# A change to a kernel

A Trainium2 kernel in Tile for eight cores. Each change is traced through the code before it is run; then its result is given, and at the end why.

## The inputs

From the reference program:

~~~python
kernel_name = 'mk_recurrent_d1_jaxref_r8_38261d'
~~~

The reference program's inputs, by name, type and shape, before any split over the cores:

~~~text
L0_attn_x: bfloat16 [16, 256, 128]
L0_attn_W_el: bfloat16 [128, 24]
L0_attn_b_el: bfloat16 [24]
L0_attn_W_le: bfloat16 [24, 128]
L0_attn_b_le: bfloat16 [128]
L0_ffn_router_w: bfloat16 [64, 128]
L0_ffn_e_bias: bfloat16 [64]
L0_ffn_Wg: bfloat16 [64, 128, 64]
L0_ffn_Wu: bfloat16 [64, 128, 64]
L0_ffn_Wd: bfloat16 [64, 64, 128]
L0_ffn_SWg: bfloat16 [128, 128]
L0_ffn_SWu: bfloat16 [128, 128]
L0_ffn_SWd: bfloat16 [128, 128]
~~~

## The kernel

This version passes the check below.

~~~python
import ml_dtypes
import numpy as np
import concourse.bass as bass
import concourse.tile as tile
from concourse import mybir
from concourse.libnrt import PhysicalAddress, get_dma_mask_from_physical, logical_to_physical_core_id
F32 = mybir.dt.float32
BF16 = mybir.dt.bfloat16
ACTF = mybir.ActivationFunctionType
ALU = mybir.AluOpType
AX = mybir.AxisListType
T = 512
NCH = 4
NH = 2
TH = T // NH
NB = 4
EB = 64 // NB
Q = 128 // EB
JJ = 64 // Q
_A = np.array([[1, 1, 1, 0, 1, 1, 1, 0, 0, 0, 1, 1], [1, 1, 0, 1, 1, 1, 0, 0, 0, 1, 1, 0], [1, 0, 1, 1, 1, 0, 0, 0, 1, 1, 0, 1], [0, 1, 1, 1, 0, 0, 0, 1, 1, 0, 1, 1], [0, 0, 0, 0, 1, 1, 1, 1, 1, 1, 1, 1], [1, 1, 1, 1, 0, 0, 0, 0, 0, 0, 0, 0], [0, 0, 0, 0, 1, 1, 1, 1, 0, 0, 0, 0], [1, 1, 0, 0, 1, 1, 0, 0, 1, 1, 0, 0], [1, 0, 1, 0, 1, 0, 1, 0, 1, 0, 1, 0], [0, 1, 0, 1, 0, 1, 0, 1, 0, 1, 0, 1], [1, 0, 0, 1, 1, 0, 0, 1, 1, 0, 0, 1], [0, 1, 1, 0, 0, 1, 1, 0, 0, 1, 1, 0]], dtype=np.float32)
def input_shard_spec():
    return {"L0_attn_x": (("core_a", "core_b", "hbm"), None, None)}
def _constants():
    n = np.arange(128)
    rows = []
    weight = []
    kk = []
    for k in range(65):
        rows.append(np.cos(2 * np.pi * k * n / 128))
        weight.append(0.0 if k == 0 else 1.0 if k == 64 else 2.0)
        kk.append(k / 128)
    for k in range(1, 64):
        rows.append(np.sin(2 * np.pi * k * n / 128))
        weight.append(2.0)
        kk.append(k / 128)
    basis = np.stack(rows)
    scaled = -basis * (np.array(weight) / 128)[:, None]
    ka = np.array(kk) + 1e-8
    c1 = np.stack([1 + 0.5 * ka, -1 - 0.1 * ka**2], 1)
    c2 = np.stack([ka - np.pi, np.pi / 2 + ka], 1)
    sgn = np.tile(np.array([[0.2, -0.2]]), (128, 1))
    scs = np.array([2, 4, 8, 16, 32])
    lx = np.log(scs.astype(np.float64))
    den = 5 * np.sum(lx * lx) - np.sum(lx) ** 2
    ws = -(5 * lx - np.sum(lx)) / den
    k1 = np.arange(1024).reshape(128, 8) + 1
    dl = np.where(k1 > 1, np.log(k1) - np.log(np.maximum(k1 - 1, 1)), 0.0)
    wk = ws[None, :, None] * dl[:, None, :]
    parts = dict(
        kvals=k1,
        wk=wk.reshape(128, 40),
        c1=c1,
        c2=c2,
        sgn=sgn,
        basis=basis,
        scaled=scaled,
    )
    off, o = {}, 0
    for k, v in parts.items():
        off[k] = (o, v.shape[1])
        o += v.shape[1]
    cm = np.concatenate(list(parts.values()), 1).astype(np.float32)
    ht = np.zeros((128, 12))
    ht[:24, :12] = np.concatenate([_A.T, np.eye(12)], axis=1).T
    rep = np.zeros((128, 64, Q))
    rep[np.arange(64), np.arange(64), :] = 1.0
    cb = np.concatenate([ht, rep.reshape(128, -1)], 1).astype(ml_dtypes.bfloat16)
    return cm, off, cb
class Kernel:
    def __init__(self, tc, ins, outs):
        self.tc, self.ins, self.out = tc, ins, outs[0]
        nc = self.nc = tc.nc
        self.V, self.S, self.G, self.PE = nc.vector, nc.scalar, nc.gpsimd, nc.tensor
    def run(self):
        tc = self.tc
        with (
            tc.tile_pool(name="const", bufs=1) as self.cp,
            tc.tile_pool(name="rot", bufs=6) as self.rp,
            tc.psum_pool(name="ps", bufs=1) as self.pp,
            tc.psum_pool(name="pgu", bufs=5) as self.pgu,
            tc.psum_pool(name="pa", bufs=1) as self.pa,
        ):
            every = self.every = self.cp.tile([128, NH, 8, TH], BF16, name="every")
            dall = self.dall = self.cp.tile([128, 8, 1], F32, name="dall")
            self.V.memset(every[:], 0.0)
            with tc.collective(replica_groups=[list(range(8))], shared_outs=[every[:], dall[:]], sems=NH + 1) as cc:
                self.cc = cc
                self.load()
                with tc.manual_schedule(engines={mybir.EngineType.PE, mybir.EngineType.DVE, mybir.EngineType.Activation, mybir.EngineType.Pool}):
                    self.norm()
                    self.experts()
                self.store()
    def sb(self, shape, dt, name):
        return self.cp.tile(shape, dt, name=name)
    def ps(self, shape, dt, name):
        return self.pp.tile(shape, dt, name=name, tag="ps")
    def gu(self, shape, dt, name):
        return self.pgu.tile(shape, dt, name=name, tag="gu")
    def K(self, name, p=128):
        o, w = self.co[name]
        return self.cst[:p, o : o + w]
    def load(self):
        nc, ins, G, S = self.nc, self.ins, self.G, self.S
        x = ins["L0_attn_x"]
        cm, self.co, cb = _constants()
        idn = nc.inline_tensor(np.eye(128).astype(ml_dtypes.bfloat16), "idn")
        cmain = nc.inline_tensor(cm, "cmain")
        cbf = nc.inline_tensor(cb, "cbf")
        sb = self.sb
        self.ident = sb([128, 128], BF16, "ident")
        self.x8 = sb([8, 128], BF16, "x8")
        self.rw = sb([64, 128], BF16, "rw")
        self.xs = sb([128, NCH, 128], BF16, "xs")
        self.cst = sb([128, cm.shape[1]], F32, "cst")
        self.bf = sb([128, cb.shape[1]], BF16, "bf")
        self.wel = sb([128, 24], F32, "wel")
        self.nbel = sb([128, 24], F32, "nbel")
        self.ebias = sb([128, 64], F32, "ebias")
        self.wle = sb([25, 128], BF16, "wle")
        self.wg = [sb([128, EB, 64], BF16, f"wg{b}") for b in range(NB)]
        self.wu = [sb([128, EB, 64], BF16, f"wu{b}") for b in range(NB)]
        self.wd = [sb([128, JJ, 128], BF16, f"wd{b}") for b in range(NB)]
        self.swg = sb([128, 128], BF16, "swg")
        self.swu = sb([128, 128], BF16, "swu")
        self.swd = sb([128, 128], BF16, "swd")
        def lw(q, b, k):
            es = slice(b * EB, (b + 1) * EB)
            if k == "d":
                q.dma_start(out=self.wd[b][:], in_=ins["L0_ffn_Wd"][es].rearrange("e (q j) h -> (e q) j h", q=Q))
            else:
                t, n = (self.wg, "L0_ffn_Wg") if k == "g" else (self.wu, "L0_ffn_Wu")
                q.dma_start(out=t[b][:], in_=ins[n][es].rearrange("e h i -> h e i"))
        q, a = nc.sync, nc.scalar
        xflat = x[:, :, :].rearrange("b s h -> (b s) h")
        q.dma_start(out=self.xs[:], in_=xflat.rearrange("(p c) h -> p c h", c=NCH))
        a.dma_start(out=self.ident[:], in_=idn[:, :])
        a.dma_start(out=self.rw[:], in_=ins["L0_ffn_router_w"][:, :])
        G.dma_start(out=self.x8[:], in_=x[0, 0:8, :])
        G.dma_start(out=self.ebias[:], in_=ins["L0_ffn_e_bias"][:].unsqueeze(0).to_broadcast([128, 64]))
        G.dma_start(out=self.wel[:], in_=ins["L0_attn_W_el"][:, :])
        G.dma_start(out=self.nbel[:], in_=ins["L0_attn_b_el"][:].unsqueeze(0).to_broadcast([128, 24]))
        lw(q, 0, "g")
        q.dma_start(out=self.swg[:], in_=ins["L0_ffn_SWg"][:, :])
        q.dma_start(out=self.swu[:], in_=ins["L0_ffn_SWu"][:, :])
        lw(q, 0, "u")
        q.dma_start(out=self.cst[:], in_=cmain[:, :])
        q.dma_start(out=self.bf[:], in_=cbf[:, :])
        q.dma_start(out=self.swd[:], in_=ins["L0_ffn_SWd"][:, :])
        lw(q, 0, "d")
        for k in "gud":
            lw(q, 1, k)
        q.dma_start(out=self.wle[0:24, :], in_=ins["L0_attn_W_le"][:, :])
        q.dma_start(out=self.wle[24:25, :], in_=ins["L0_attn_b_le"][:].unsqueeze(0))
        for b in (2, 3):
            for k in "gud":
                lw(q, b, k)
    def split3(self, E, src, out, tmp):
        E.tensor_copy(out[0], src)
        E.tensor_tensor(tmp, src, out[0], ALU.subtract)
        E.tensor_copy(out[1], tmp)
        E.tensor_tensor(out[2], tmp, out[1], ALU.subtract)
    def norm(self):
        V, S, G, PE, sb, ps = self.V, self.S, self.G, self.PE, self.sb, self.gu
        xs, ident = self.xs, self.ident
        bits = self.bits = sb([128, NCH, 25], BF16, "bits")
        G.memset(bits[:], 1.0)
        ones = sb([128, 128], BF16, "ones16")
        V.memset(ones[:], 1.0)
        self.onesf = sb([128, 128], F32, "onesf")
        G.memset(self.onesf[:], 1.0)
        st = sb([128, NCH, 6], F32, "st")
        mv = sb([128, NCH, 2], F32, "mv")
        rs = self.rs = sb([128, NCH], F32, "rs")
        st8 = sb([8, 6], F32, "st8")
        mv8 = sb([8, 2], F32, "mv8")
        rs8 = sb([8, 2], F32, "rs8")
        V.memset(rs8[:], -0.5)
        acc8 = sb([8, 5], F32, "acc8")
        cnt8 = sb([8, 5], F32, "cnt8")
        V.memset(acc8[:], 0.0)
        V.memset(cnt8[:], 0.0)
        ebh = self.ebh = sb([128, 64], F32, "ebh")
        G.tensor_scalar(ebh[:], self.ebias[:], 0.5, None, ALU.add)
        G.tensor_scalar(self.nbel[:], self.nbel[:], -1.0, None, ALU.mult)
        S.preload_act_table(ACTF.Sqrt)
        pxt = ps([128, NCH, 128], BF16, "pxt")
        xt = self.xt = sb([128, NCH, 128], BF16, "xt")
        for c in range(NCH):
            PE.transpose(pxt[:, c, :], xs[:, c, :], ident[:])
        for c in range(NCH):
            V.bn_stats(st[:, c, :], xs[:, c, :])
        for c in range(NCH):
            V.bn_aggr(mv[:, c, :], st[:, c, :])
        prw = ps([128, 64], BF16, "prw")
        PE.transpose(prw[:], self.rw[:], ident[0:64, 0:64])
        rwt = sb([128, 64], BF16, "rwt")
        S.copy(rwt[:], prw[:])
        S.copy(xt[:], pxt[:])
        pws = ps([128, 64], F32, "pws")
        PE.matmul(pws[:], lhsT=ones[:], rhs=rwt[:], start=True, stop=True)
        nws = sb([128, 64], F32, "nws")
        V.tensor_scalar(rs[:], mv[:, :, 1], 1e-5, None, ALU.add)
        S.activation(rs[:], rs[:], ACTF.Sqrt)
        S.preload_act_table(ACTF.Silu)
        V.bn_stats(st8[:], self.x8[:])
        V.tensor_scalar(nws[:], pws[:], -1.0, None, ALU.mult)
        V.bn_aggr(mv8[:], st8[:])
        G.tensor_scalar(mv8[:, 1:2], mv8[:, 1:2], 1e-5, None, ALU.add)
        G.tensor_tensor(rs8[:, 0:1], mv8[:, 1:2], rs8[:, 1:2], ALU.pow)
        plg = ps([128, NCH, 64], F32, "plg")
        for c in range(NCH):
            PE.matmul(plg[:, c, :], lhsT=xt[:, c, :], rhs=rwt[:], start=True, stop=True)
        lg = sb([128, NCH, 64], F32, "lg")
        def logit(c):
            V.scalar_tensor_tensor(lg[:, c, :], nws[:], mv[:, c, 0:1], plg[:, c, :], ALU.mult, ALU.add)
        logit(0)
        V.reciprocal(rs[:], rs[:])
        logit(1)
        xn = sb([128, NCH, 128], BF16, "xn")
        pxb = ps([128, T], BF16, "pxb")
        rsh = sb([128, NCH], F32, "rsh")
        th = self.th = sb([128, NCH, 64], F32, "th")
        V.tensor_scalar(rsh[:], rs[:], 0.5, None, ALU.mult)
        for c in range(NCH):
            if c > 1:
                logit(c)
            S.activation(th[:, c, :], lg[:, c, :], ACTF.Tanh, scale=rsh[:, c : c + 1])
            V.tensor_scalar(xn[:, c, :], xs[:, c, :], mv[:, c, 0:1], rs[:, c : c + 1], ALU.subtract, ALU.mult)
            PE.transpose(pxb[:, c * 128 : (c + 1) * 128], xn[:, c, :], ident[:])
        sc = self.sc = sb([128, NCH, 64], F32, "sc")
        S.activation(sc[:], th[:], ACTF.Copy, scale=0.5, bias=0.5)
        xb = self.xb = sb([128, T], BF16, "xb")
        V.tensor_copy(xb[:], pxb[:])
        xn8 = self.xn8 = sb([8, 128], F32, "xn8")
        V.tensor_scalar(xn8[:], self.x8[:], mv8[:, 0:1], rs8[:, 0:1], ALU.subtract, ALU.mult)
        self.acc8, self.cnt8 = acc8, cnt8
        self.box = [(1, 4), (1, 16), (1, 64), (2, 128), (8, 128)]
        self.junk = [sb([8, 128], F32, f"junk{k}") for k in range(5)]
    def route(self, fill):
        V, S, G, PE, sb, ps = self.V, self.S, self.G, self.PE, self.sb, self.gu
        th = self.th
        sc = self.sc
        sfc = sb([128, NCH, 8, 8], F32, "sfc")
        V.scalar_tensor_tensor(sfc[:].rearrange("p c g k -> p c (g k)"), th[:], 0.5, self.ebh[:].unsqueeze(1).to_broadcast([128, NCH, 64]), ALU.mult, ALU.add)
        fill()
        a = sfc[:].rearrange("p c g k -> p (c g) k")
        NG = NCH * 8
        h1 = sb([128, NG, 4], F32, "h1")
        l1 = sb([128, NG, 4], F32, "l1")
        V.tensor_tensor(h1[:], a[:, :, 0:4], a[:, :, 4:8], ALU.max)
        V.tensor_tensor(l1[:], a[:, :, 0:4], a[:, :, 4:8], ALU.min)
        fill()
        h2 = sb([128, NG, 2], F32, "h2")
        m2 = sb([128, NG, 2], F32, "m2")
        l2 = sb([128, NG, 2], F32, "l2")
        V.tensor_tensor(h2[:], h1[:, :, 0:2], h1[:, :, 2:4], ALU.max)
        V.tensor_tensor(m2[:], h1[:, :, 0:2], h1[:, :, 2:4], ALU.min)
        V.tensor_tensor(l2[:], l1[:, :, 0:2], l1[:, :, 2:4], ALU.max)
        fill()
        V.tensor_tensor(l2[:], l2[:], m2[:], ALU.max)
        fill()
        h3 = sb([128, NG, 1], F32, "h3")
        m3 = sb([128, NG, 1], F32, "m3")
        l3 = sb([128, NG, 1], F32, "l3")
        V.tensor_tensor(h3[:], h2[:, :, 0:1], h2[:, :, 1:2], ALU.max)
        V.tensor_tensor(m3[:], h2[:, :, 0:1], h2[:, :, 1:2], ALU.min)
        V.tensor_tensor(l3[:], l2[:, :, 0:1], l2[:, :, 1:2], ALU.max)
        fill()
        V.tensor_tensor(l3[:], l3[:], m3[:], ALU.max)
        fill()
        gs = sb([128, NCH, 8], F32, "gs")
        V.tensor_tensor(gs[:].rearrange("p c (g o) -> p (c g) o", o=1), h3[:], l3[:], ALU.add)
        fill()
        g8 = sb([128, NCH, 8], F32, "g8")
        for c in range(NCH):
            V.max(g8[:, c, :], gs[:, c, :])
        fill()
        V.memset(g8[:, :, 4:8], 3e38)
        fill()
        gr = sb([128, NCH, 8], F32, "gr")
        for c in range(NCH):
            V.match_replace(gr[:, c, :], g8[:, c, :], gs[:, c, :], -1e30)
        fill()
        mk = sb([128, NCH, 64], F32, "mk")
        V.scalar_tensor_tensor(
            mk[:].rearrange("p c (g k) -> p (c g) k", k=8),
            gr[:].rearrange("p c (g o) -> p (c g) o", o=1).to_broadcast([128, NG, 8]),
            -1e30, a, ALU.is_equal, ALU.mult,
        )
        fill()
        e8 = sb([128, NCH, 8], F32, "e8")
        rp = sb([128, NCH, 64], F32, "rp")
        ws = sb([128, NCH, 64], F32, "ws")
        sm = sb([128, NCH], F32, "sm")
        cf = sb([128, NCH, 64], BF16, "cf")
        for c in range(NCH):
            V.max(e8[:, c, :], mk[:, c, :])
        for c in range(NCH):
            V.match_replace(rp[:, c, :], e8[:, c, :], mk[:, c, :], -1e30)
        for c in range(NCH):
            V.scalar_tensor_tensor(ws[:, c, :], rp[:, c, :], -1e30, sc[:, c, :], ALU.is_equal, ALU.mult, accum_out=sm[:, c : c + 1])
        fill()
        V.tensor_scalar(sm[:], sm[:], 1e-20, 0.4, ALU.add, ALU.mult)
        fill()
        V.reciprocal(sm[:], sm[:])
        fill()
        V.tensor_tensor(cf[:], ws[:], sm[:].unsqueeze(2).to_broadcast([128, NCH, 64]), ALU.mult)
        self.cf = cf
        c64 = sb([64, T], BF16, "c64")
        yield
        pct = self.pctile
        V.tensor_copy(c64[:], pct[:])
        yield
        self.ct = []
        for b in range(NB):
            pcr = ps([128, T], F32, "pcr")
            PE.matmul(pcr[:], lhsT=self.bf[0:64, 12 + b * 128 : 140 + b * 128], rhs=c64[:], start=True, stop=True)
            t = sb([128, T], BF16, f"ct{b}")
            if b == 0:
                V.tensor_copy(t[:], pcr[:])
            else:
                S.copy(t[:], pcr[:])
            self.ct.append(t)
            yield
    def pct(self):
        pct = self.pctile = self.gu([64, T], BF16, "pct")
        for c in range(NCH):
            self.PE.transpose(pct[:, c * 128 : (c + 1) * 128], self.cf[:, c, :], self.ident[:])
    def prefix(self):
        V, PE, sb, ps = self.V, self.PE, self.sb, self.ps
        for s, (n, w) in enumerate(self.box):
            V.scalar_tensor_tensor(
                self.junk[s][0:n, 0:w], self.xn8[0:n, 0:w], 4.0 ** -(s + 1), self.onesf[0:n, 0:w], ALU.mult, ALU.mult,
                accum_out=self.acc8[0:n, s : s + 1],
            )
            yield
    def steps(self):
        V, S, G, PE, sb, ps, K = self.V, self.S, self.G, self.PE, self.sb, self.ps, self.K
        xn8, ident, bf, cc = self.xn8, self.ident, self.bf, self.cc
        pmean = ps([8, 5], F32, "pmean")
        PE.matmul(pmean[:], lhsT=self.onesf[0:8, 0:8], rhs=self.acc8[:], start=True, stop=True)
        yield 10
        mean8 = sb([8, 5], F32, "mean8")
        V.tensor_copy(mean8[:], pmean[:])
        for s, (n, w) in enumerate(self.box):
            V.scalar_tensor_tensor(
                self.junk[s][0:n, 0:w], xn8[0:n, 0:w], mean8[0:n, s : s + 1], self.onesf[0:n, 0:w], ALU.is_gt, ALU.mult,
                accum_out=self.cnt8[0:n, s : s + 1],
            )
            if s == 3:
                yield 11
        yield 12
        pcnt = ps([128, 5], F32, "pcnt")
        PE.matmul(pcnt[:], lhsT=self.onesf[0:8, :], rhs=self.cnt8[:], start=True, stop=True)
        yield 13
        cge = sb([128, 5, 8], F32, "cge")
        V.tensor_tensor(cge[:], pcnt[:].unsqueeze(2).to_broadcast([128, 5, 8]), K("kvals").unsqueeze(1).to_broadcast([128, 5, 8]), ALU.is_ge)
        dpart = sb([128, 1], F32, "dpart")
        junk2 = sb([128, 40], F32, "junk2")
        V.scalar_tensor_tensor(
            junk2[:], cge[:].rearrange("p s k -> p (s k)"), 1.0, K("wk"), ALU.mult, ALU.mult, accum_out=dpart[:],
        )
        yield 14
        pd = ps([128, 1], F32, "pd")
        PE.matmul(pd[:], lhsT=self.onesf[:], rhs=dpart[:], start=True, stop=True)
        yield 15
        Dm = sb([128, 1], F32, "Dm")
        V.tensor_scalar(Dm[:], pd[:], 1.0, 2.0, ALU.max, ALU.min)
        inc = cc.remote_dma_broadcast_einops(self.dall[:], Dm[:], remote_sem=cc.sems[NH], repeat="R p f -> S p R f")
        yield 18
        cc.wait_inc(cc.sems[NH], inc, acquire=[self.dall[:]])
        yield 19
        D = self.dall[:, 0, :]
        ar = sb([128, 2], F32, "ar")
        V.scalar_tensor_tensor(ar[:], K("sgn"), D, K("c1"), ALU.mult, ALU.add)
        V.scalar_tensor_tensor(ar[:], ar[:], D, K("c2"), ALU.mult, ALU.add)
        sn = sb([128, 2], F32, "sn")
        S.activation(sn[:], ar[:], ACTF.Sin)
        yield 20
        R = sb([128, 1], F32, "R")
        V.tensor_tensor(R[:], sn[:, 0:1], sn[:, 1:2], ALU.mult)
        br = sb([128, 128], F32, "br")
        V.tensor_scalar(br[:], K("scaled"), R[:], None, ALU.mult)
        yield 21
        pC = ps([128, 128], F32, "pC")
        PE.matmul(pC[:], lhsT=br[:], rhs=K("basis"), start=True, stop=True)
        yield 22
        Cf = sb([128, 128], F32, "Cf")
        Cb = sb([128, 128], BF16, "Cb")
        S.copy(Cf[:], pC[:])
        S.copy(Cb[:], pC[:])
        yield 23
        pM = ps([128, 24], F32, "pM")
        PE.matmul(pM[:], lhsT=Cf[:], rhs=self.wel[:], start=True, stop=True)
        yield 24
        M = sb([128, 24], F32, "M")
        M3 = sb([128, 3, 24], BF16, "M3")
        mt = sb([128, 24], F32, "mt")
        S.copy(M[:], pM[:])
        self.split3(G, M[:], [M3[:, k, :] for k in range(3)], mt[:])
        yield 25
        plat = ps([128, NCH, 24], F32, "plat")
        for c in range(NCH):
            for k in range(3):
                PE.matmul(plat[:, c, :], lhsT=self.xt[:, c, :], rhs=M3[:, k, :], start=k == 0, stop=k == 2)
        yield 26
        bits = self.bits
        for c in range(NCH):
            V.scalar_tensor_tensor(bits[:, c, 0:24], plat[:, c, :], self.rs[:, c : c + 1], self.nbel[:], ALU.mult, ALU.is_gt)
        yield 27
        pb = ps([24, T], BF16, "pb")
        for c in range(NCH):
            PE.transpose(pb[:, c * 128 : (c + 1) * 128], bits[:, c, 0:24], ident[:])
        bt = sb([24, T], BF16, "bt")
        S.copy(bt[:], pb[:])
        yield 28
        psyn = ps([128, NCH, 12], F32, "psyn")
        for c in range(NCH):
            PE.matmul(psyn[:, c, :], lhsT=bt[:, c * 128 : (c + 1) * 128], rhs=bf[0:24, 0:12], start=True, stop=True)
        yield 28
        syn = sb([128, NCH, 12], F32, "syn")
        V.tensor_scalar(syn[:], psyn[:], 0.5, None, ALU.is_gt)
        wt = sb([128, NCH], F32, "wt")
        V.tensor_reduce(wt[:], syn[:], AX.X, ALU.add)
        fix = sb([128, NCH, 12], BF16, "fix")
        V.scalar_tensor_tensor(fix[:], wt[:].unsqueeze(2).to_broadcast([128, NCH, 12]), 3.5, syn[:], ALU.is_lt, ALU.mult)
        V.tensor_tensor(bits[:, :, 0:12], bits[:, :, 0:12], fix[:], ALU.not_equal)
        yield 29
        pb2 = ps([25, T], BF16, "pb2")
        for c in range(NCH):
            PE.transpose(pb2[:, c * 128 : (c + 1) * 128], bits[:, c, :], ident[:])
        bt2 = sb([25, T], BF16, "bt2")
        S.copy(bt2[:], pb2[:])
        yield 30
        pss = ps([128, T], F32, "pss")
        PE.matmul(pss[:], lhsT=Cb[:], rhs=self.xb[:], start=True, stop=False)
        PE.matmul(pss[:], lhsT=self.wle[:], rhs=bt2[:], start=False, stop=True)
        sT = self.sT = sb([128, T], BF16, "sT")
        S.copy(sT[:], pss[:])
        yield 100
    def experts(self):
        V, S, G, PE, sb, rp = self.V, self.S, self.G, self.PE, self.sb, self.rp
        acc = [self.pa.tile([128, TH], F32, name=f"acc{h}", tag=f"acc{h}") for h in range(NH)]
        units = [("s", 0, None)]
        units += [(b, j, None) for b in (0, 1) for j in range(JJ)]
        units += [(b, j, hf) for hf in range(NH) for b in (2, 3) for j in range(0, JJ, 2)]
        n = len(units)
        nd = [0] * NH
        total = 1 + NB * JJ
        early = 8
        sT, uT, tT, hT = {}, {}, {}, {}
        def gate(i):
            b, j, hf = units[i]
            g = self.gu([128, 512], F32, "g")
            up = self.gu([128, 512], F32, "u")
            for w, sw, o in ((self.wg, self.swg, g), (self.wu, self.swu, up)):
                if b == "s":
                    PE.matmul(o[:], lhsT=sw[:], rhs=self.xb[:], start=True, stop=True)
                    continue
                v = w[b][:].rearrange("h e (q j) -> h (e q) j", j=JJ)
                if hf is None:
                    PE.matmul(o[:], lhsT=v[:, :, j], rhs=self.xb[:], start=True, stop=True)
                else:
                    for k in range(2):
                        PE.matmul(o[:, k * TH : (k + 1) * TH], lhsT=v[:, :, j + k], rhs=self.xb[:, hf * TH : (hf + 1) * TH], start=True, stop=True)
            s = rp.tile([128, 512], BF16, name="s", tag="s", bufs=10)
            S.activation(s[:], g[:], ACTF.Silu)
            if i < 11 or i % 2:
                uc = rp.tile([128, 512], BF16, name="uc", tag="uc", bufs=10)
                S.copy(uc[:], up[:])
                up = uc
            sT[i], uT[i] = s, up
        def prod(E, i):
            t = rp.tile([128, 512], BF16, name="t", tag="t", bufs=14)
            E.tensor_tensor(t[:], uT[i][:], sT[i][:], ALU.mult)
            tT[i] = t
        def coef(E, i):
            b, j, hf = units[i]
            t = tT[i]
            if b == "s":
                hT[i] = t
                return
            h = rp.tile([128, 512], BF16, name="h", tag="h", bufs=12)
            if hf is None:
                E.tensor_tensor(h[:], t[:], self.ct[b][:], ALU.mult)
            else:
                E.tensor_tensor(
                    h[:].rearrange("p (k t) -> p k t", k=2), t[:].rearrange("p (k t) -> p k t", k=2),
                    self.ct[b][:, hf * TH : (hf + 1) * TH].unsqueeze(1).to_broadcast([128, 2, TH]), ALU.mult,
                )
            hT[i] = h
        def down(i):
            b, j, hf = units[i]
            for k in range(2):
                a = k if hf is None else hf
                w = self.swd[:] if b == "s" else self.wd[b][:, j if hf is None else j + k, :]
                nd[a] += 1
                PE.matmul(acc[a][:], lhsT=w, rhs=hT[i][:, k * TH : (k + 1) * TH], start=nd[a] == 1, stop=nd[a] == total)
        pre = self.prefix()
        route = self.route(lambda: next(pre, None))
        def warm():
            PE.matmul(acc[0][:], lhsT=self.ident[:], rhs=self.xb[:, 0:TH], start=True, stop=True)
        for i in range(4):
            gate(i)
            prod(G, i)
            warm()
        next(route)
        for i in range(4, early):
            gate(i)
            if i < 6:
                prod(G, i)
            warm()
        self.pct()
        prod(V, 6)
        next(route)
        steps = self.steps()
        at = next(steps)
        pool_h = [i for i in range(1, 31) if i % 8 in (0, 2, 3, 5, 6)]
        dve_h = [i for i in range(1, n) if i not in pool_h]
        ndown = 0
        coef(V, 0)
        for i in range(early, n + 4):
            if i < n:
                gate(i)
            if i in (8, 9, 11, 13):
                next(route)
            if i == early:
                prod(V, 7)
            if early < i <= n:
                prod(V, i - 1)
            quota = 2
            while dve_h and dve_h[0] <= i - 2 and quota:
                coef(V, dve_h.pop(0))
                quota -= 1
            while pool_h and pool_h[0] <= i - 2 and (len(pool_h) and pool_h[0] <= i - 2):
                coef(G, pool_h.pop(0))
                if i < 20:
                    break
            quota = 0 if i < 10 else 2 if i - ndown > 8 else 1
            while quota and ndown < n - 2:
                down(ndown)
                ndown += 1
                quota -= 1
                if ndown == 25:
                    self.final(0, acc[0])
            while at <= i:
                at = next(steps)
        while ndown < n:
            down(ndown)
            ndown += 1
        self.final(1, acc[1])
    def final(self, hf, acc):
        V, S, PE, sb, ps, tc, cc = self.V, self.S, self.PE, self.sb, self.ps, self.tc, self.cc
        gT = sb([128, TH], BF16, f"gT{hf}")
        S.activation(gT[:], acc[:], ACTF.Silu)
        nch = NCH // NH
        cs = slice(hf * nch, (hf + 1) * nch)
        fT = sb([128, TH], BF16, f"fT{hf}")
        V.tensor_tensor(fT[:], gT[:], self.sT[:, hf * TH : (hf + 1) * TH], ALU.mult)
        pf = ps([128, nch, 128], BF16, "pf")
        for c in range(nch):
            PE.transpose(pf[:, c, :], fT[:, c * 128 : (c + 1) * 128], self.ident[:])
        res = sb([128, nch, 128], BF16, f"res{hf}")
        V.tensor_tensor(res[:], pf[:], self.xs[:, cs, :], ALU.add)
        ov = self.ov = self.out[:, :, :].rearrange("b s h -> (b s) h").rearrange("(r p f c) h -> p r f (c h)", r=8, p=128, f=NH)
        self.nc.sync.dma_start(out=ov[:, 0, hf, :], in_=res[:].rearrange("p c h -> p (c h)"))
        for arm in tc.SwitchCoreId([mybir.EngineType.Pool]):
            base = arm.logical - arm.logical % 8
            rank = arm.logical % 8
            me = arm.pa
            dst = PhysicalAddress.from_phys(logical_to_physical_core_id(base, arm.node_id_4), node_id=arm.node_id_4)
            if rank == 0:
                if hf == 0:
                    cc.wait_entry_barrier(synchronizes=[self.every[:, hf]])
                    continue
                n = 0
                for r in range(1, 8):
                    src = logical_to_physical_core_id(base + r, arm.node_id_4)
                    n += bin(get_dma_mask_from_physical(src, dst.phys)).count("1")
                for f in range(NH):
                    cc.wait_inc(cc.sems[f], n, acquire=[self.every[:, f]])
            else:
                cc.remote_dma(
                    self.every[:, hf, rank, :], res[:].rearrange("p c h -> p (c h)"), remote_sem=cc.sems[hf],
                    pid=dst.pnc, routing_id=dst.rid,
                    dma_engine_mask=get_dma_mask_from_physical(me.phys, dst.phys),
                )
    def store(self):
        for hf in range(NH):
            q = (self.nc.sync, self.nc.scalar)[hf]
            q.dma_start(out=self.ov[:, 1:8, hf, :], in_=self.every[:, hf, 1:8, :])
def kernel(tc, ins, outs):
    Kernel(tc, ins, outs).run()
~~~

## The check

Each version is built for the chip and then run in the instruction-level simulator with its race detector on. The run must end, and the outputs must be finite and agree with the reference within bounds. A version can fail by a data race, a semaphore race, a deadlock, NaN or inf, wrong values, a read of memory that it has not written, or a refusal by the build. The simulator fills memory that was never written with NaN and refuses most reads of bytes that still belong to an earlier tile. Tile gives a tile its slot at its first write; tiles of one tag take their slots in the order in which the code first writes them, while other ready work may be reordered; a deadlock over slots is found when the kernel is built. The race detector takes semaphore waits and drains, with what follows from them, as order. Queue order serves between TensorE's matmuls and transposes, except in the row-tile case below; on another engine it does not order a compute instruction's write after an earlier compute instruction's read, whatever the distance. It also counts as data races, when nothing orders them, two engines on one PSUM bank and 32-partition quadrant, reads included; two matmuls from different row tiles of one tiling mode into one bank and quadrant; and two Pool instructions in which different Q7 cores both read or both write the same 16 partitions, the cores being counted from each operand's start partition. A wait on an engine's compute instruction covers its earlier compute instructions. Most reads of SBUF or PSUM bytes last written under another tensor's name are refused, padding included.

## Change 1, to the kernel above

~~~diff
--- before.py
+++ after.py
@@ -11,8 +11,8 @@
 AX = mybir.AxisListType
 T = 512
 NCH = 4
-NH = 2
-TH = T // NH
+PARTS = [(0, 384), (384, 512)]
+NH = len(PARTS)
 NB = 4
 EB = 64 // NB
 Q = 128 // EB
@@ -80,16 +80,15 @@
             tc.psum_pool(name="pgu", bufs=5) as self.pgu,
             tc.psum_pool(name="pa", bufs=1) as self.pa,
         ):
-            every = self.every = self.cp.tile([128, NH, 8, TH], BF16, name="every")
+            every = self.every = self.cp.tile([128, 8, T], BF16, name="every")
             dall = self.dall = self.cp.tile([128, 8, 1], F32, name="dall")
-            self.V.memset(every[:], 0.0)
+            self.V.memset(every[:, 1:8, :], 0.0)
             with tc.collective(replica_groups=[list(range(8))], shared_outs=[every[:], dall[:]], sems=NH + 1) as cc:
                 self.cc = cc
                 self.load()
-                with tc.manual_schedule(engines={mybir.EngineType.PE, mybir.EngineType.DVE, mybir.EngineType.Activation, mybir.EngineType.Pool}):
+                with tc.manual_schedule(engines={mybir.EngineType.PE, mybir.EngineType.DVE, mybir.EngineType.Activation, mybir.EngineType.Pool, mybir.EngineType.SP}):
                     self.norm()
                     self.experts()
-                self.store()
     def sb(self, shape, dt, name):
         return self.cp.tile(shape, dt, name=name)
     def ps(self, shape, dt, name):
@@ -134,7 +133,7 @@
         xflat = x[:, :, :].rearrange("b s h -> (b s) h")
         q.dma_start(out=self.xs[:], in_=xflat.rearrange("(p c) h -> p c h", c=NCH))
         a.dma_start(out=self.ident[:], in_=idn[:, :])
-        a.dma_start(out=self.rw[:], in_=ins["L0_ffn_router_w"][:, :])
+        q.dma_start(out=self.rw[:], in_=ins["L0_ffn_router_w"][:, :])
         G.dma_start(out=self.x8[:], in_=x[0, 0:8, :])
         G.dma_start(out=self.ebias[:], in_=ins["L0_ffn_e_bias"][:].unsqueeze(0).to_broadcast([128, 64]))
         G.dma_start(out=self.wel[:], in_=ins["L0_attn_W_el"][:, :])
@@ -194,8 +193,8 @@
         prw = ps([128, 64], BF16, "prw")
         PE.transpose(prw[:], self.rw[:], ident[0:64, 0:64])
         rwt = sb([128, 64], BF16, "rwt")
+        S.copy(xt[:], pxt[:])
         S.copy(rwt[:], prw[:])
-        S.copy(xt[:], pxt[:])
         pws = ps([128, 64], F32, "pws")
         PE.matmul(pws[:], lhsT=ones[:], rhs=rwt[:], start=True, stop=True)
         nws = sb([128, 64], F32, "nws")
@@ -312,16 +311,14 @@
         V.tensor_copy(c64[:], pct[:])
         yield
         self.ct = []
+        pcr = ps([128, T], F32, "pcr")
+        PE.matmul(pcr[:], lhsT=self.bf[0:EB, 12 : 140], rhs=c64[0:EB, :], start=True, stop=True)
         for b in range(NB):
-            pcr = ps([128, T], F32, "pcr")
-            PE.matmul(pcr[:], lhsT=self.bf[0:64, 12 + b * 128 : 140 + b * 128], rhs=c64[:], start=True, stop=True)
-            t = sb([128, T], BF16, f"ct{b}")
-            if b == 0:
-                V.tensor_copy(t[:], pcr[:])
-            else:
-                S.copy(t[:], pcr[:])
-            self.ct.append(t)
-            yield
+            self.ct.append(sb([128, T], BF16, f"ct{b}"))
+        V.tensor_copy(self.ct[0][:], pcr[:])
+        for b in range(1, NB):
+            self.nc.sync.dma_start(out=self.ct[b][:], in_=c64[b * EB : (b + 1) * EB, :].unsqueeze(1).to_broadcast([EB, Q, T]))
+        yield
     def pct(self):
         pct = self.pctile = self.gu([64, T], BF16, "pct")
         for c in range(NCH):
@@ -440,66 +437,69 @@
         yield 100
     def experts(self):
         V, S, G, PE, sb, rp = self.V, self.S, self.G, self.PE, self.sb, self.rp
-        acc = [self.pa.tile([128, TH], F32, name=f"acc{h}", tag=f"acc{h}") for h in range(NH)]
-        units = [("s", 0, None)]
-        units += [(b, j, None) for b in (0, 1) for j in range(JJ)]
-        units += [(b, j, hf) for hf in range(NH) for b in (2, 3) for j in range(0, JJ, 2)]
+        acc = [self.pa.tile([128, hi - lo], F32, name=f"acc{lo}", tag=f"acc{lo}") for lo, hi in PARTS]
+        units = [("s", [0], 0, T)]
+        units += [(b, [j], 0, T) for b in (0, 1, 2) for j in range(JJ)]
+        last_a = len(units) + JJ - 1
+        for lo, hi in PARTS:
+            k = 512 // (hi - lo)
+            units += [(3, list(range(j, j + k)), lo, hi) for j in range(0, JJ, k)]
         n = len(units)
-        nd = [0] * NH
+        nd = [0] * len(PARTS)
         total = 1 + NB * JJ
         early = 8
         sT, uT, tT, hT = {}, {}, {}, {}
         def gate(i):
-            b, j, hf = units[i]
-            g = self.gu([128, 512], F32, "g")
-            up = self.gu([128, 512], F32, "u")
-            for w, sw, o in ((self.wg, self.swg, g), (self.wu, self.swu, up)):
-                if b == "s":
-                    PE.matmul(o[:], lhsT=sw[:], rhs=self.xb[:], start=True, stop=True)
-                    continue
-                v = w[b][:].rearrange("h e (q j) -> h (e q) j", j=JJ)
-                if hf is None:
-                    PE.matmul(o[:], lhsT=v[:, :, j], rhs=self.xb[:], start=True, stop=True)
-                else:
-                    for k in range(2):
-                        PE.matmul(o[:, k * TH : (k + 1) * TH], lhsT=v[:, :, j + k], rhs=self.xb[:, hf * TH : (hf + 1) * TH], start=True, stop=True)
-            s = rp.tile([128, 512], BF16, name="s", tag="s", bufs=10)
+            b, js, lo, hi = units[i]
+            w, m = hi - lo, len(js)
+            g = self.gu([128, m * w], F32, "g")
+            up = self.gu([128, m * w], F32, "u")
+            for wt, sw, o in ((self.wg, self.swg, g), (self.wu, self.swu, up)):
+                for k, j in enumerate(js):
+                    lhs = sw[:] if b == "s" else wt[b][:].rearrange("h e (q j) -> h (e q) j", j=JJ)[:, :, j]
+                    PE.matmul(o[:, k * w : (k + 1) * w], lhsT=lhs, rhs=self.xb[:, lo:hi], start=True, stop=True)
+            s = rp.tile([128, m * w], BF16, name="s", tag="s", bufs=10)
             S.activation(s[:], g[:], ACTF.Silu)
             if i < 11 or i % 2:
-                uc = rp.tile([128, 512], BF16, name="uc", tag="uc", bufs=10)
+                uc = rp.tile([128, m * w], BF16, name="uc", tag="uc", bufs=10)
                 S.copy(uc[:], up[:])
                 up = uc
             sT[i], uT[i] = s, up
         def prod(E, i):
-            t = rp.tile([128, 512], BF16, name="t", tag="t", bufs=14)
+            t = rp.tile(list(sT[i].shape), BF16, name="t", tag="t", bufs=14)
             E.tensor_tensor(t[:], uT[i][:], sT[i][:], ALU.mult)
             tT[i] = t
         def coef(E, i):
-            b, j, hf = units[i]
+            b, js, lo, hi = units[i]
+            w, m = hi - lo, len(js)
             t = tT[i]
             if b == "s":
                 hT[i] = t
                 return
-            h = rp.tile([128, 512], BF16, name="h", tag="h", bufs=12)
-            if hf is None:
-                E.tensor_tensor(h[:], t[:], self.ct[b][:], ALU.mult)
+            h = rp.tile([128, m * w], BF16, name="h", tag="h", bufs=12)
+            if m == 1:
+                E.tensor_tensor(h[:], t[:], self.ct[b][:, lo:hi], ALU.mult)
             else:
                 E.tensor_tensor(
-                    h[:].rearrange("p (k t) -> p k t", k=2), t[:].rearrange("p (k t) -> p k t", k=2),
-                    self.ct[b][:, hf * TH : (hf + 1) * TH].unsqueeze(1).to_broadcast([128, 2, TH]), ALU.mult,
+                    h[:].rearrange("p (k t) -> p k t", k=m), t[:].rearrange("p (k t) -> p k t", k=m),
+                    self.ct[b][:, lo:hi].unsqueeze(1).to_broadcast([128, m, w]), ALU.mult,
                 )
             hT[i] = h
         def down(i):
-            b, j, hf = units[i]
-            for k in range(2):
-                a = k if hf is None else hf
-                w = self.swd[:] if b == "s" else self.wd[b][:, j if hf is None else j + k, :]
-                nd[a] += 1
-                PE.matmul(acc[a][:], lhsT=w, rhs=hT[i][:, k * TH : (k + 1) * TH], start=nd[a] == 1, stop=nd[a] == total)
+            b, js, lo, hi = units[i]
+            w = hi - lo
+            for k, j in enumerate(js):
+                lhs = self.swd[:] if b == "s" else self.wd[b][:, j, :]
+                for a, (pl, ph) in enumerate(PARTS):
+                    l, r = max(lo, pl), min(hi, ph)
+                    if l >= r:
+                        continue
+                    nd[a] += 1
+                    PE.matmul(acc[a][:], lhsT=lhs, rhs=hT[i][:, k * w + l - lo : k * w + r - lo], start=nd[a] == 1, stop=nd[a] == total)
         pre = self.prefix()
         route = self.route(lambda: next(pre, None))
         def warm():
-            PE.matmul(acc[0][:], lhsT=self.ident[:], rhs=self.xb[:, 0:TH], start=True, stop=True)
+            PE.matmul(acc[0][:, 0:256], lhsT=self.ident[:], rhs=self.xb[:, 0:256], start=True, stop=True)
         for i in range(4):
             gate(i)
             prod(G, i)
@@ -515,14 +515,24 @@
         next(route)
         steps = self.steps()
         at = next(steps)
-        pool_h = [i for i in range(1, 31) if i % 8 in (0, 2, 3, 5, 6)]
+        pool_h = [i for i in range(1, n - 3) if i % 8 in (0, 2, 3, 5, 6)]
         dve_h = [i for i in range(1, n) if i not in pool_h]
         ndown = 0
+        fin = None
+        def drain():
+            nonlocal ndown, fin
+            down(ndown)
+            ndown += 1
+            if ndown == last_a + 1:
+                fin = self.final(0, acc[0])
+                next(fin)
+            elif ndown == last_a + 2:
+                next(fin)
         coef(V, 0)
-        for i in range(early, n + 4):
+        for i in range(early, n + 6):
             if i < n:
                 gate(i)
-            if i in (8, 9, 11, 13):
+            if i == 8:
                 next(route)
             if i == early:
                 prod(V, 7)
@@ -532,62 +542,66 @@
             while dve_h and dve_h[0] <= i - 2 and quota:
                 coef(V, dve_h.pop(0))
                 quota -= 1
-            while pool_h and pool_h[0] <= i - 2 and (len(pool_h) and pool_h[0] <= i - 2):
+            while pool_h and pool_h[0] <= i - 2:
                 coef(G, pool_h.pop(0))
                 if i < 20:
                     break
-            quota = 0 if i < 10 else 2 if i - ndown > 8 else 1
-            while quota and ndown < n - 2:
-                down(ndown)
-                ndown += 1
-                quota -= 1
-                if ndown == 25:
-                    self.final(0, acc[0])
             while at <= i:
                 at = next(steps)
+            quota = 0 if i < 10 else 2 if i - ndown > 8 else 1
+            while quota and ndown < n - 1 and ndown in hT:
+                drain()
+                quota -= 1
         while ndown < n:
-            down(ndown)
-            ndown += 1
-        self.final(1, acc[1])
-    def final(self, hf, acc):
-        V, S, PE, sb, ps, tc, cc = self.V, self.S, self.PE, self.sb, self.ps, self.tc, self.cc
-        gT = sb([128, TH], BF16, f"gT{hf}")
+            drain()
+        fin = self.final(1, acc[1])
+        next(fin)
+        next(fin)
+    def final(self, a, acc):
+        V, S, PE, sb, ps, tc, cc, q = self.V, self.S, self.PE, self.sb, self.ps, self.tc, self.cc, self.nc.sync
+        lo, hi = PARTS[a]
+        nch = (hi - lo) // 128
+        cs = slice(lo // 128, hi // 128)
+        gT = sb([128, hi - lo], BF16, f"gT{a}")
         S.activation(gT[:], acc[:], ACTF.Silu)
-        nch = NCH // NH
-        cs = slice(hf * nch, (hf + 1) * nch)
-        fT = sb([128, TH], BF16, f"fT{hf}")
-        V.tensor_tensor(fT[:], gT[:], self.sT[:, hf * TH : (hf + 1) * TH], ALU.mult)
+        fT = sb([128, hi - lo], BF16, f"fT{a}")
+        V.tensor_tensor(fT[:], gT[:], self.sT[:, lo:hi], ALU.mult)
+        yield
         pf = ps([128, nch, 128], BF16, "pf")
         for c in range(nch):
             PE.transpose(pf[:, c, :], fT[:, c * 128 : (c + 1) * 128], self.ident[:])
-        res = sb([128, nch, 128], BF16, f"res{hf}")
+        res = sb([128, nch, 128], BF16, f"res{a}")
         V.tensor_tensor(res[:], pf[:], self.xs[:, cs, :], ALU.add)
-        ov = self.ov = self.out[:, :, :].rearrange("b s h -> (b s) h").rearrange("(r p f c) h -> p r f (c h)", r=8, p=128, f=NH)
-        self.nc.sync.dma_start(out=ov[:, 0, hf, :], in_=res[:].rearrange("p c h -> p (c h)"))
+        resf = res[:].rearrange("p c h -> p (c h)")
+        ov = self.ov = self.out[:, :, :].rearrange("b s h -> (b s) h").rearrange("(r p c) h -> p r (c h)", r=8, p=128)
+        if a == 0:
+            q.dma_start(out=ov[:, 0, lo:hi], in_=resf)
         for arm in tc.SwitchCoreId([mybir.EngineType.Pool]):
             base = arm.logical - arm.logical % 8
             rank = arm.logical % 8
             me = arm.pa
             dst = PhysicalAddress.from_phys(logical_to_physical_core_id(base, arm.node_id_4), node_id=arm.node_id_4)
             if rank == 0:
-                if hf == 0:
-                    cc.wait_entry_barrier(synchronizes=[self.every[:, hf]])
+                if a == 0:
+                    cc.wait_entry_barrier(synchronizes=[self.every[:, :, lo:hi]])
                     continue
                 n = 0
                 for r in range(1, 8):
                     src = logical_to_physical_core_id(base + r, arm.node_id_4)
                     n += bin(get_dma_mask_from_physical(src, dst.phys)).count("1")
-                for f in range(NH):
-                    cc.wait_inc(cc.sems[f], n, acquire=[self.every[:, f]])
+                for f, (l, h) in enumerate(PARTS):
+                    cc.wait_inc(cc.sems[f], n, acquire=[self.every[:, :, l:h]])
             else:
                 cc.remote_dma(
-                    self.every[:, hf, rank, :], res[:].rearrange("p c h -> p (c h)"), remote_sem=cc.sems[hf],
+                    self.every[:, rank, lo:hi], resf, remote_sem=cc.sems[a],
                     pid=dst.pnc, routing_id=dst.rid,
                     dma_engine_mask=get_dma_mask_from_physical(me.phys, dst.phys),
                 )
-    def store(self):
-        for hf in range(NH):
-            q = (self.nc.sync, self.nc.scalar)[hf]
-            q.dma_start(out=self.ov[:, 1:8, hf, :], in_=self.every[:, hf, 1:8, :])
+        if a:
+            l, h = PARTS[0]
+            q.dma_start(out=ov[:, 1:8, l:h], in_=self.every[:, 1:8, l:h])
+            q.dma_start(out=ov[:, 0, lo:hi], in_=resf)
+            self.nc.scalar.dma_start(out=ov[:, 1:8, lo:hi], in_=self.every[:, 1:8, lo:hi])
+        yield
 def kernel(tc, ins, outs):
     Kernel(tc, ins, outs).run()
~~~

### Trace

1. The hunks, in order.
 - Constants: `PARTS = [(0, 384), (384, 512)]`, `NH = 2`; `TH` goes.
 - `run`: `every` is [128, 8, 512], its memset covers rows 1:8, SP joins the manual schedule, and `store` goes.
 - `load`: `rw` moves to the SP queue. `norm`: the two ScalarE copies swap.
 - `route`: one `pcr` with K=16; `ct1..3` by DMA from `c64`.
 - `experts`: new units, tiles of 512 or 384 columns, banks `acc0` and `acc384`, a new drain loop.
 - `final`: a generator that also holds the stores.

2. Constants and names. `EB=16, Q=8, JJ=8`. `TH` was used in `run`, `experts` and `final`; all those uses are rewritten. `sems=NH + 1` is still 3, and `cc.sems[NH]` stays the D semaphore.

3. Is row 0 of `every` read unwritten? The readers are `self.every[:, 1:8, l:h]` and `self.every[:, 1:8, lo:hi]`. Row 0 appears only in `acquire=`/`synchronizes=` lists and `shared_outs`; `dall` in the passing code is also a shared output without a memset. Remote writes go to `self.every[:, rank, lo:hi]` with rank 1..7. Cores other than rank 0 store the zeros of the memset. No reader touches row 0.

4. The ScalarE swap. `xt` comes from `pxt`, `rwt` from `prw`; PE fills both earlier, in separate `gu` slots. Up to `pxb`, the pool gives `pxt, prw, pws, plg, pxb`, five slots for five tiles. `pws` needs `rwt`, which is still emitted before it. The `rw` DMA has its own Tile dependency to `PE.transpose(prw[:], ...)`, whichever queue issues it.

5. The small `pcr`. `rep[e, e, :] = 1`, so columns 12..140 of `bf` hold entries for e = 0..15, eight columns each. Rows 16..63 of that block were zero, so `bf[0:EB]` against `c64[0:EB]` gives the same ct0. Both operands start at partition 0, and the output has its own bank. Equal.

6. The ct DMAs. Source `c64[b * EB : (b + 1) * EB, :].unsqueeze(1).to_broadcast([EB, Q, T])`: dim 0 steps one partition over 16, then step 0 over 8, then 512 contiguous elements. Destination [128, 512] walks partition e*8+q, the order which `"h e (q j) -> h (e q) j"` and `"(e q) j h"` use. The Trainium skill's DMA page warns against later dims that step whole partitions; a step of 0 does not, and the page allows a source that repeats. No destination element is named twice. Dtypes are BF16 on both sides, so HWDGE needs no cast. Is the rank difference ([16, 8, 512] into [128, 512]) refused? Element counts are equal at 65536 and the order agrees; the printed lines do not show the builder's shape check, so this stays a residue. The write and the reads in `coef` are Tile-tracked.

7. Route trips. The generator stops after allocating `c64`, after the copy from `pct`, and after the DMAs. The three `next(route)` calls are the ones before unit 4, after `self.pct()`, and at i=8. `coef(V, dve_h.pop(0))` first runs later in trip 8, so `self.ct` exists. ct1 is first needed by unit 9, at i=11. SP has only unconditioned loads ahead of the ct DMAs.

8. Units. Index 0 is "s", 1..24 are b=0..2, `last_a = 25 + 8 - 1 = 32`. Part 0: k = 512//384 = 1, units 25..32. Part 1: k = 4, units 33 and 34. n = 35. Counts: nd[0] = 1+24+8 = 33; nd[1] = 1+24+2*4 = 33; `total` = 33, so start and stop flags land once each. Unit 33 against part 0 gives l=384, r=384, and is skipped.

9. PSUM. acc0 takes 1536 bytes, acc384 512: one bank each; 5 + 1 + 2 = 8 banks. `warm` writes 256 columns of acc0, and the first real matmul has `start`, which clears the bits of the bank and overwrites all 384 columns. Four `start=True` matmuls into quarters of one `g` clear bits, not data, and none accumulates.

10. Do the slots or the drain deadlock? pool_h = 2, 3, 5, 6, 8, 10, 11, 13, ... 30; dve_h = 1, 4, 7, 9, 12, ... 31..34.
 - i=8: h for 1, 4, 2. i=9: 7, 3. i=10: 5; downs 0, 1. i=11: 9, 6; downs 2, 3. i=12: 8; down 4.
 - From here i - ndown = 8, so one down per trip. i=14: 12, 11, making 12 h tiles. i=15: 13 is the 13th and takes unit 1's slot; down 1 was emitted at i=10. i=16 and i=17: 14 and 15 need one freed slot each, and downs 2, 3 and 4 are emitted by i=12.
 - i=20: down 12. i=35: down 27. i=40, the last trip of `range(8, 41)`: down 32, `ndown` = 33.
 The t tag: t14 at i=15 needs one slot freed by then, and several qualify: t1's reader is its coef at i=8, t0's is down 0 at i=10. s and uc: gate(10) needs units whose prods are emitted. For even units past 11, `up` waits for prod one trip later: three `gu` tiles live, five slots. Each allocation waits only on earlier-emitted readers.

11. `final` timing. `self.sT` is made by the step reached when `at` = 30, at i=30; `final(0)` starts at i=40. Its first `next` emits gT and fT; down 33 makes `ndown` 34 and runs the rest. After down 34, `final(1)` gets two `next` calls for two yields. The single `ps` slot is free after pss is copied, and pf of part 0 is read by the add before pf of part 1. ScalarE reads acc0 while PE writes acc384: different banks.

12. Operand shapes. `prod` on Pool covers i < 6, where `uc` is in SBUF. Pool coefs read t, ct and h, all SBUF. For m=4, `ct[:, 384:512]` broadcasts to [128, 4, 128] against t viewed the same way. All start at partition 0.

13. Output mapping. Input row p*4+c is column c*128+p of `xb`; transposing chunk c returns p, and `res` adds `xs[:, cs, :]`. `"(r p c) h -> p r (c h)"` puts chunk c at columns c*128..; 0:384 holds c=0..2 and 384:512 holds c=3. Remote and local writes use the same slices.

14. Stores and waits. With `store` gone, its reads sit after the Pool switch of part 1, where rank 0 runs `cc.wait_inc(cc.sems[f], n, acquire=[self.every[:, :, l:h]])` for both parts. Acquired ranges cover both stored ranges. The three SP stores come in program order after it; the local part 0 store only needs res0. Rank 0 waits on peers, and peers wait on nothing that rank 0 does after that wait, so no cycle forms. n counts the same masks, one remote DMA per part and peer.

15. Weighing: no race, starved slot or wrong index was found. The riskiest new access is the broadcast DMA into `ct[b]`, closed by the order in `self.bf`'s layout and `"(e q) j h"`; its rank mismatch is the remaining build risk. The forecast is a pass.

Verdict before the run: it passes the check (chance of passing: 77 in 100).

### Result

The version passed the check.

## Why change 1 passed

A near version deadlocked:

~~~text
concourse.bass_interp.DeadlockException: Deadlock detected!
 Core 0 deadlocked waiting for Sem101 (collective_0_88), sem=0 is_ge 80 in instruction I-4721
 Core 0 deadlocked waiting for Sem96 (barrier_Pool_Activation_PE_DVE_SP_gather), sem=3 is_ge 4 in instruction I-3775
~~~

From that version to this one:

~~~diff
--- before.py
+++ after.py
@@ -519,4 +519,14 @@
         dve_h = [i for i in range(1, n) if i not in pool_h]
         ndown = 0
+        fin = None
+        def drain():
+            nonlocal ndown, fin
+            down(ndown)
+            ndown += 1
+            if ndown == last_a + 1:
+                fin = self.final(0, acc[0])
+                next(fin)
+            elif ndown == last_a + 2:
+                next(fin)
         coef(V, 0)
         for i in range(early, n + 6):
@@ -541,15 +551,8 @@
             quota = 0 if i < 10 else 2 if i - ndown > 8 else 1
             while quota and ndown < n - 1 and ndown in hT:
-                down(ndown)
-                ndown += 1
+                drain()
                 quota -= 1
-                if ndown == last_a + 1:
-                    fin = self.final(0, acc[0])
-                    next(fin)
-                elif ndown == last_a + 2:
-                    next(fin)
         while ndown < n:
-            down(ndown)
-            ndown += 1
+            drain()
         fin = self.final(1, acc[1])
         next(fin)
~~~

The weakest place is the generator `final`, whose part 0 needs two `next(fin)` calls: the first emits `gT` and `fT`, the second the transposes, `res`, the local store and `cc.remote_dma`. With one down per trip from i=12, the last trip (i=40) issues down 32. So `ndown` becomes 33 = `last_a + 1`, and part 0 has had only its first `next`. Downs 33 and 34 belong to `while ndown < n`. Since that loop now calls `drain()`, down 33 makes `ndown` 34 = `last_a + 2` and the second half is emitted.

In the near version that loop called bare `down(ndown)`. The second half of part 0 was never emitted, and `fin = self.final(1, acc[1])` dropped the paused generator. No peer sent part 0. Part 1 still announced `cc.wait_inc(cc.sems[f], n, ...)` for both parts. `cc.wait_inc` only declares the count; the store that reads `every[:, 1:8, l:h]` has to wait for it. That fits `collective_0_88`, `sem=0 is_ge 80`, which likely is `cc.sems[0]`. The gather barrier at 3 of 4 is likely SP, held at that store.

The rule comes from the code and the message: an announced count needs a sender that was emitted.

On a chip. No chip run of this version is shown, and a pass in the simulator leaves that open.

The trace in hindsight. The forecast was right. Steps 10 and 11 decided it: down 32 at i=40, then down 33 making `ndown` 34 and running the rest of part 0; both recount correctly.

Two statements are false. Step 14 says "The three SP stores come in program order after it": after the part 1 switch only two stores are on `nc.sync`; the third is on `nc.scalar`, and the local part 0 store is issued earlier, before the part 0 switch. Step 12 says that the Pool coefs read `h`; `coef` reads `t` and `ct` and writes `h`, which leaves its conclusion, all SBUF, standing.

The rank mismatch left open in step 6 is settled for the build and the simulator: the broadcast into `ct[b]` is accepted and gives right values there. Step 15 named that access the riskiest and did not mention the split generator, where the near version broke.

To carry over. When an emitter becomes a generator advanced at fixed loop counts, run the main loop's last trip by hand and check that the tail loop still makes every remaining `next`, above all where the skipped part holds the send for a semaphore count announced elsewhere.
